# A change to a kernel

A Trainium2 kernel in Tile. Each change is traced through the code before it is run; then its result is given, and at the end why.

## The inputs

From the reference program:

~~~python
kernel_name = 'mk_conv_preact_d4_conv_nhwc32_5b8aab'
~~~

The reference program's inputs, by name, type and shape:

~~~text
x: float32 [1, 256, 256, 32]
L0_conv_ln_gamma: float32 [32]
L0_conv_ln_beta: float32 [32]
L0_conv_Wq: float32 [32, 256]
L0_conv_Wk: float32 [32, 256]
L0_conv_Wv: float32 [32, 256]
L0_conv_Wg: float32 [32, 256]
L0_conv_Wo: float32 [256, 32]
L0_conv_bo: float32 [32]
L3_conv_W_lat: float32 [32, 128]
L3_conv_b_lat: float32 [128]
L3_conv_W_cell: float32 [2, 256, 512]
L3_conv_b_cell: float32 [2, 512]
L3_conv_gn_gamma: float32 [2, 512]
L3_conv_gn_beta: float32 [2, 512]
L3_conv_W_out: float32 [128, 32]
L3_conv_b_out: float32 [32]
~~~

## The kernel

This version passes the check below.

~~~python
from contextlib import ExitStack
import numpy as np
import concourse.bass as bass
import concourse.tile as tile
from concourse import mybir
from concourse.masks import make_identity
from concourse._compat import with_exitstack
F32 = mybir.dt.float32
AF = mybir.ActivationFunctionType
ALU = mybir.AluOpType
AX = mybir.AxisListType
PSUM = bass.MemoryType.PSUM
S = 256
T = 256
C = 32
J = 4
NB = T // J
P = 128
H = 128
L = 2
D = 256
GN_EPS = 1e-5
LN_EPS = 1e-5
SOBEL_EPS = 1e-6
CELL_EPS = 1e-5
K_GN, K_CEN, K_AVG, K_SOBEL = 0, 1, 2, 3
NK = 3 + 10
def _constants():
    eye = np.eye(C)
    group = np.kron(np.ones((J, J)), np.kron(np.eye(C // 2), np.ones((2, 2)))) / (2 * J)
    avg = np.kron(np.eye(J), np.full((C, C), 1.0 / C))
    cen = np.eye(P) - avg
    pool = np.zeros((T, T))
    for w in range(T):
        near = [v for v in (w - 1, w, w + 1) if 0 <= v < T]
        pool[w, near] = 1.0 / len(near)
    diff = np.eye(T, k=-1) - np.eye(T, k=1)
    smooth = np.eye(T, k=-1) + 2 * np.eye(T) + np.eye(T, k=1)
    mats = [group, cen, avg]
    for op in (diff @ pool, smooth @ pool):
        op = op / 12.0
        for out_b, in_b in ((1, 0), (1, 1), (1, 2), (0, 0), (NB - 1, NB - 1)):
            part = op[out_b * J : out_b * J + J, in_b * J : in_b * J + J]
            mats.append(np.kron(part.T, eye))
    return np.ascontiguousarray(np.stack(mats, axis=1).astype(np.float32))
@with_exitstack
def net_kernel(
    ctx: ExitStack,
    tc: tile.TileContext,
    x: bass.AP,
    ln_gamma: bass.AP,
    ln_beta: bass.AP,
    w_v: bass.AP,
    w_g: bass.AP,
    w_o: bass.AP,
    b_o: bass.AP,
    w_lat: bass.AP,
    b_lat: bass.AP,
    w_cell: bass.AP,
    b_cell: bass.AP,
    gn_gamma: bass.AP,
    gn_beta: bass.AP,
    w_out: bass.AP,
    b_out: bass.AP,
    consts: bass.AP,
    out: bass.AP,
):
    nc = tc.nc
    x_nat = x.rearrange("b (h p) w c -> p (b h) w c", p=P)
    out_nat = out.rearrange("b (h p) w c -> p (b h) w c", p=P)
    cp = ctx.enter_context(tc.tile_pool(name="const", bufs=1))
    big = ctx.enter_context(tc.tile_pool(name="big", bufs=1))
    small = ctx.enter_context(tc.tile_pool(name="small", bufs=2))
    second = ExitStack()
    big2 = second.enter_context(tc.tile_pool(name="big2", bufs=1))
    xa = big.tile([P, NB, S], F32, name="xa")
    xb = big2.tile([P, NB, S], F32, name="xb")
    ident = cp.tile([P, P], F32, name="ident")
    make_identity(nc, ident)
    kt = cp.tile([P, NK, P], F32, name="kt")
    nc.scalar.dma_start(out=kt, in_=consts)
    def eps_tile(value, name):
        t = cp.tile([P, 1], F32, name=name)
        nc.gpsimd.memset(t, value)
        return t
    gn_eps = eps_tile(GN_EPS, "gn_eps")
    ln_eps = eps_tile(LN_EPS, "ln_eps")
    sobel_eps = eps_tile(SOBEL_EPS, "sobel_eps")
    def per_channel(v, name):
        t = cp.tile([P, 1], F32, name=name)
        for j in range(J):
            nc.gpsimd.dma_start(out=t[j * C : (j + 1) * C, :], in_=v.rearrange("(c o) -> c o", o=1))
        return t
    gamma4 = per_channel(ln_gamma, "gamma4")
    beta4 = per_channel(ln_beta, "beta4")
    bo4 = per_channel(b_o, "bo4")
    bout4 = per_channel(b_out, "bout4")
    def four_times(w, n, name):
        t = cp.tile([P, n], F32, name=name)
        for j in range(J):
            nc.gpsimd.dma_start(out=t[j * C : (j + 1) * C, :], in_=w)
        return t
    wv4 = four_times(w_v, D, "wv4")
    wg4 = four_times(w_g, D, "wg4")
    wo = cp.tile([P, D // P, C], F32, name="wo")
    nc.gpsimd.dma_start(out=wo, in_=w_o.rearrange("(k p) c -> p k c", p=P))
    NST = NB // 2
    def new_stats():
        return small.tile([P, NST, nc.vector.BN_STATS_DIM], F32, name="stats")
    def group_norm(stats, psum):
        mv = small.tile([P, nc.vector.BN_AGGR_DIM], F32, name="mv")
        nc.vector.bn_aggr(mv, stats)
        pm = psum.tile([P, 1], F32, name="pm", tag="pm", bufs=1)
        nc.tensor.matmul(pm, lhsT=kt[:, K_GN, :], rhs=mv[:, 0:1], start=True, stop=True)
        mean = small.tile([P, 1], F32, name="mean")
        nc.vector.tensor_copy(mean, pm)
        d = small.tile([P, 1], F32, name="d")
        nc.vector.tensor_sub(d, mv[:, 0:1], mean)
        q = small.tile([P, 1], F32, name="q")
        nc.vector.scalar_tensor_tensor(q, d, d, mv[:, 1:2], ALU.mult, ALU.add)
        pv = psum.tile([P, 1], F32, name="pv", tag="pm", bufs=1)
        nc.tensor.matmul(pv, lhsT=kt[:, K_GN, :], rhs=q, start=True, stop=True)
        std = small.tile([P, 1], F32, name="std")
        nc.scalar.activation(std, pv, AF.Sqrt, bias=gn_eps)
        scale = small.tile([P, 1], F32, name="scale")
        nc.vector.reciprocal(scale, std)
        bias = small.tile([P, 1], F32, name="bias")
        nc.vector.scalar_tensor_tensor(bias, mean, -1.0, scale, ALU.mult, ALU.mult)
        return scale, bias
    stats = new_stats()
    WL = 32
    with tc.tile_pool(name="nat", bufs=3) as natp, tc.tile_pool(
        name="ps_in", bufs=4, space=PSUM
    ) as ps_in:
        for w0 in range(0, T, WL):
            nat = natp.tile([P, 2, WL, C], F32, name="nat")
            for h in range(2):
                nc.sync.dma_start(out=nat[:, h], in_=x_nat[:, h, w0 : w0 + WL, :])
            for b2 in range(WL // (2 * J)):
                pt = ps_in.tile([P, 2, 2, P], F32, name="pt")
                for b in range(2):
                    for h in range(2):
                        lo = (b2 * 2 + b) * J
                        nc.tensor.transpose(
                            pt[:, b, h, :],
                            nat[:, h, lo : lo + J, :].rearrange("p w c -> p (w c)"),
                            ident,
                        )
                blk = w0 // J + b2 * 2
                dst = xa[:, blk : blk + 2, :].rearrange("p b s -> p (b s)")
                nc.scalar.copy(dst, pt.rearrange("p b h s -> p (b h s)"))
                nc.vector.bn_stats(stats[:, blk // 2, :], dst)
        gn = group_norm(stats, ps_in)
    KS = NST // 4
    pairs = [(g * KS + ks, g, ks) for ks in range(KS) for g in range(4)]
    def pair(t, k):
        return t[:, 2 * k : 2 * k + 2, :].rearrange("p b s -> p (b s)")
    with tc.tile_pool(name="ln", bufs=4) as lnp:
        avg = lnp.tile([P, KS, KS, J], F32, name="avg", bufs=1)
        nc.gpsimd.memset(avg, 0.0)
        for ks in range(KS):
            nc.gpsimd.tensor_copy(avg[:, ks, ks, :], kt[:, K_AVG, 0:P:C])
        spread = lnp.tile([P, KS * J, C], F32, name="spread", bufs=1)
        for g in range(4):
            rows = slice(g * C, (g + 1) * C)
            nc.gpsimd.tensor_copy(
                spread[rows], ident[rows, rows].unsqueeze(2).to_broadcast([C, KS * J, C])
            )
        rstd = lnp.tile([P, 2 * S], F32, name="rstd", bufs=1)
        with tc.tile_pool(name="ps_ln", bufs=6, space=PSUM) as ps_ln, tc.tile_pool(
            name="ps_var", bufs=1, space=PSUM
        ) as ps_var:
            cen = lnp.tile([P, P], F32, name="cen", bufs=1)
            nc.vector.tensor_scalar(cen, kt[:, K_CEN, :], gn[0], None, ALU.mult)
            pcb = ps_var.tile([P, 1], F32, name="pcb")
            nc.tensor.matmul(pcb, lhsT=kt[:, K_CEN, :], rhs=gn[1], start=True, stop=True)
            cb = lnp.tile([P, 1], F32, name="cb", bufs=1)
            nc.vector.tensor_copy(cb, pcb)
            pvar = ps_var.tile([P, 2 * S], F32, name="pvar")
            sqs = {}
            def variance(k, g, ks):
                nc.tensor.matmul(
                    pvar[g * C : (g + 1) * C, :],
                    lhsT=avg[:, ks].rearrange("p k j -> p (k j)"),
                    rhs=sqs.pop(k),
                    start=ks == 0,
                    stop=ks == KS - 1,
                )
            for i, (k, g, ks) in enumerate(pairs):
                pc = ps_ln.tile([P, 2 * S], F32, name="pc")
                nc.tensor.matmul(pc, lhsT=cen, rhs=pair(xa, k), start=True, stop=True)
                sqs[k] = lnp.tile([P, 2 * S], F32, name="sq", bufs=10)
                nc.scalar.activation(sqs[k], pc, AF.Square, bias=cb)
                nc.vector.tensor_scalar(pair(xb, k), pc, cb, None, ALU.add)
                if g == 3 and ks:
                    for q in pairs[i - 7 : i - 3]:
                        variance(*q)
            for q in pairs[-4:]:
                variance(*q)
            std = lnp.tile([P, 2 * S], F32, name="std", bufs=1)
            nc.scalar.activation(std, pvar, AF.Sqrt, bias=ln_eps)
            nc.vector.reciprocal(rstd, std)
        with tc.tile_pool(name="ps_sp", bufs=8, space=PSUM) as ps_sp:
            for k, g, ks in pairs:
                rows = slice(g * C, (g + 1) * C)
                pb = ps_sp.tile([P, 2 * S], F32, name="pb")
                nc.tensor.matmul(
                    pb,
                    lhsT=spread[rows, ks * J : (ks + 1) * J, :].rearrange("p j c -> p (j c)"),
                    rhs=rstd[rows, :],
                    start=True,
                    stop=True,
                )
                nc.vector.tensor_mul(pair(xb, k), pair(xb, k), pb)
                nc.gpsimd.tensor_scalar(
                    pair(xb, k), pair(xb, k), gamma4, beta4, ALU.mult, ALU.add
                )
    stats = new_stats()
    with tc.tile_pool(name="at", bufs=3) as atp, tc.tile_pool(
        name="ps_g", bufs=4, space=PSUM
    ) as ps_g, tc.tile_pool(name="ps_v", bufs=4, space=PSUM) as ps_v:
        gates, gated = {}, {}
        def inner(w, u, j, ps):
            i, half = divmod(u, 2)
            k = pairs[i][0]
            rows = slice(j * C, (j + 1) * C)
            mn = xb[rows, 2 * k : 2 * k + 2, :].rearrange("p b s -> p (b s)")
            nc.tensor.matmul(
                ps, lhsT=w[rows, half * P : (half + 1) * P], rhs=mn, start=True, stop=True
            )
            return ps
        def gate(u):
            pgs = [
                inner(wg4, u, j, ps_g.tile([P, 2 * S], F32, name="pg")) for j in range(J)
            ]
            for j, pg in enumerate(pgs):
                gates[u, j] = sg = atp.tile([P, 2 * S], F32, name="sg", bufs=8)
                nc.scalar.activation(sg, pg, AF.Sigmoid)
        def value(u):
            pvs = [
                inner(wv4, u, j, ps_v.tile([P, 2 * S], F32, name="pv")) for j in range(J)
            ]
            for j, pv in enumerate(pvs):
                gated[u, j] = o = atp.tile([P, 2 * S], F32, name="o", bufs=17)
                nc.vector.tensor_mul(o, pv, gates.pop((u, j)))
        def project(i):
            po = ps_g.tile([P, 2 * S], F32, name="pg")
            for half in range(2):
                for j in range(J):
                    nc.tensor.matmul(
                        po[j * C : (j + 1) * C, :],
                        lhsT=wo[:, half, :],
                        rhs=gated.pop((2 * i + half, j)),
                        start=half == 0,
                        stop=half == 1,
                    )
            dst = pair(xa, pairs[i][0])
            nc.vector.scalar_tensor_tensor(dst, po, bo4, dst, ALU.add, ALU.add)
            nc.vector.bn_stats(stats[:, i, :], dst)
        with tc.manual_schedule():
            gate(0)
            for i in range(NST):
                value(2 * i)
                gate(2 * i + 1)
                value(2 * i + 1)
                if i + 1 < NST:
                    gate(2 * i + 2)
                if i >= 1:
                    project(i - 1)
            project(NST - 1)
    with tc.tile_pool(name="ps_gn", bufs=1, space=PSUM) as ps_gn:
        gn = group_norm(stats, ps_gn)
    RING = 8
    Q = P // 2
    def sobel_layer(src, dst, scale, bias):
        stats = new_stats()
        stack = ExitStack()
        kp = stack.enter_context(tc.tile_pool(name="sobk", bufs=1))
        sp = stack.enter_context(tc.tile_pool(name="sob", bufs=2))
        ps_s = stack.enter_context(tc.tile_pool(name="ps_s", bufs=3, space=PSUM))
        ps_c = stack.enter_context(tc.tile_pool(name="ps_c", bufs=2, space=PSUM))
        along = [kp.tile([P, RING, S], F32, name="sh"), kp.tile([P, RING, S], F32, name="dh")]
        pps = [kp.tile([P, 2, S + 2], F32, name=f"pp{i}") for i in range(2)]
        for pp in pps:
            nc.gpsimd.memset(pp[:, :, 0 : S + 2 : S + 1], 0.0)
        v = {}
        def flat(t):
            return t.rearrange("p b s -> p (b s)")
        def ring(k):
            b = 2 * k % RING
            return slice(b, b + 2)
        def normalize(k):
            for key, t in (
                ("xp", ps_c.tile([P, 2, S], F32, name="xp")),
                ("xn", sp.tile([P, 2, S], F32, name="xn")),
            ):
                v[key, k] = t
                nc.scalar.activation(
                    flat(t), pair(src, k), AF.Identity, scale=scale, bias=bias
                )
        def twos(k):
            u = v["u", k] = sp.tile([P, 2, S - 1], F32, name="u")
            xn, xp = v.pop(("xn", k)), v["xp", k]
            nc.vector.tensor_add(u, xn[:, :, 0 : S - 1], xp[:, :, 1:S])
        def ends(k):
            nc.scalar.mul(
                pps[k % 2][:, :, 1 : S + 1 : S - 1], v["u", k][:, :, 0 : S - 1 : S - 2], 1.5
            )
        def threes(k):
            u, xp = v.pop(("u", k)), v.pop(("xp", k))
            nc.vector.tensor_add(pps[k % 2][:, :, 2:S], u[:, :, 0 : S - 2], xp[:, :, 2:S])
        def fours(k):
            pp = pps[k % 2]
            w = v["v", k] = sp.tile([P, 2, S + 1], F32, name="v")
            nc.vector.tensor_add(w, pp[:, :, 0 : S + 1], pp[:, :, 1 : S + 2])
        def smooth(k):
            w = v.pop(("v", k))
            nc.gpsimd.tensor_add(along[0][:, ring(k), :], w[:, :, 0:S], w[:, :, 1 : S + 1])
        def difference(k):
            pp = pps[k % 2]
            nc.gpsimd.tensor_sub(along[1][:, ring(k), :], pp[:, :, 0:S], pp[:, :, 2 : S + 2])
        def centre(k, which):
            pg = v["pg", which, k] = ps_s.tile([P, 2, S], F32, name=f"pg{which}")
            k0 = K_SOBEL + 5 * which
            b = 2 * k % RING
            if 0 < k < NST - 1:
                nc.tensor.matmul(
                    flat(pg),
                    lhsT=kt[:, k0 + 1, :],
                    rhs=flat(along[which][:, ring(k), :]),
                    start=True,
                    stop=False,
                )
                return
            for i in range(2):
                m = 3 if 2 * k + i == 0 else 4 if 2 * k + i == NB - 1 else 1
                nc.tensor.matmul(
                    pg[:, i, :],
                    lhsT=kt[:, k0 + m, :],
                    rhs=along[which][:, b + i, :],
                    start=i == 0,
                    stop=False,
                )
        def edges(k, which):
            pg = v["pg", which, k]
            k0 = K_SOBEL + 5 * which
            sides = []
            for m, first, rows, cols in (
                (0, 2 * k - 1, slice(Q, P), slice(0, Q)),
                (2, 2 * k + 1, slice(0, Q), slice(Q, P)),
            ):
                blocks = [(n, n - first) for n in (first, first + 1) if 0 <= n < NB]
                parts = []
                if len(blocks) == 2 and (first + 1) % RING:
                    b = first % RING
                    parts.append((flat(along[which][rows, b : b + 2, :]), flat(pg[cols])))
                else:
                    for n, i in blocks:
                        parts.append((along[which][rows, n % RING, :], pg[cols, i, :]))
                sides.append([(kt[rows, k0 + m, cols], rhs, out) for rhs, out in parts])
            while any(sides):
                for side in sides:
                    if side:
                        w, rhs, out = side.pop(0)
                        nc.tensor.matmul(out, lhsT=w, rhs=rhs, start=False, stop=not side)
        def square(k, which):
            pg = flat(v["pg", which, k])
            sq = pg if which else sp.tile([P, 2 * S], F32, name="sq")
            v["sq", which, k] = sq
            nc.scalar.activation(sq, pg, AF.Square)
        def total(k):
            ss = v["ss", k] = sp.tile([P, 2 * S], F32, name="ss")
            nc.vector.tensor_add(ss, v.pop(("sq", 0, k)), v["sq", 1, k])
        def root(k):
            mag = v["mag", k] = v.pop(("sq", 1, k))
            nc.scalar.activation(mag, v.pop(("ss", k)), AF.Sqrt, bias=sobel_eps)
        def residual(k):
            nc.vector.tensor_add(pair(dst, k), pair(src, k), v.pop(("mag", k)))
        def statistics(k):
            nc.vector.bn_stats(stats[:, k, :], pair(dst, k))
        every = 4.0
        parts = [
            (-1.45, normalize, ()),
            (0.0, twos, ()),
            (0.66, ends, ()),
            (0.66, threes, ()),
            (1.32, fours, ()),
            (1.4, difference, ()),
            (2.05, smooth, ()),
            (2.6 + 4.0, centre, (1,)),
            (3.46 + 4.0, centre, (0,)),
            (0.3 + 8.0, edges, (1,)),
            (1.35 + 8.0, edges, (0,)),
            (1.5 + 8.0, square, (1,)),
            (2.5 + 8.0, square, (0,)),
            (3.2 + 8.0, total, ()),
            (0.0 + 12.0, root, ()),
            (1.98 + 12.0, residual, ()),
            (2.6 + 12.0, statistics, ()),
        ]
        todo = [
            (k * every + when, k, part, args) for k in range(NST) for when, part, args in parts
        ]
        todo.sort(key=lambda e: e[:2])
        with tc.manual_schedule():
            for _, k, part, args in todo:
                part(k, *args)
        stack.close()
        with tc.tile_pool(name="ps_n", bufs=1, space=PSUM) as ps_n:
            return group_norm(stats, ps_n)
    gn = sobel_layer(xa, xb, *gn)
    gn = sobel_layer(xb, xa, *gn)
    second.close()
    lw = ctx.enter_context(tc.tile_pool(name="lw", bufs=1))
    weights, plain = recurrent_weights(
        tc, lw, kt, ident, bout4, gn, w_lat, b_lat, w_cell, b_cell, gn_gamma, gn_beta, w_out
    )
    with tc.If(plain > 0) as arms:
        recurrence(tc, xa, out_nat, ident, weights, True)
    with arms.Else():
        recurrence(tc, xa, out_nat, ident, weights, False)
KX = C + 1
X1 = 64
def recurrent_weights(
    tc, lw, kt, ident, bout4, gn, w_lat, b_lat, w_cell, b_cell, gn_gamma, gn_beta, w_out
):
    nc = tc.nc
    G = 4 * H
    stack = ExitStack()
    tmp = stack.enter_context(tc.tile_pool(name="lwt", bufs=1))
    wc = lw.tile([P, L, 2, G], F32, name="wc")
    for l in range(L):
        nc.scalar.dma_start(out=wc[:, l], in_=w_cell[l].rearrange("(k p) m -> p k m", p=P))
    wm = tmp.tile([P, L * 2 * 4], F32, name="wm")
    wcg = wc.rearrange("p l k (g m) -> p (l k g) m", g=4)
    nc.vector.tensor_reduce(wm, wcg, AX.X, ALU.add)
    nc.vector.tensor_scalar_mul(wm, wm, 1.0 / H)
    for i in range(L * 2 * 4):
        nc.vector.tensor_scalar(wcg[:, i, :], wcg[:, i, :], wm[:, i : i + 1], None, ALU.subtract)
    bc = tmp.tile([KX, L, G], F32, name="bc")
    nc.gpsimd.memset(bc, 0.0)
    nc.scalar.dma_start(out=bc[C : C + 1], in_=b_cell.rearrange("(o l) m -> o l m", o=1))
    bm = tmp.tile([KX, L * 4], F32, name="bm")
    bcg = bc.rearrange("p l (g m) -> p (l g) m", g=4)
    nc.vector.tensor_reduce(bm, bcg, AX.X, ALU.add)
    nc.vector.tensor_scalar_mul(bm, bm, 1.0 / H)
    for i in range(L * 4):
        nc.vector.tensor_scalar(bcg[:, i, :], bcg[:, i, :], bm[:, i : i + 1], None, ALU.subtract)
    lat = tmp.tile([KX, H], F32, name="lat")
    nc.scalar.dma_start(out=lat[0:C, :], in_=w_lat)
    nc.scalar.dma_start(out=lat[C:KX, :], in_=b_lat.rearrange("(o p) -> o p", o=1))
    wout = lw.tile([P, C], F32, name="wout")
    nc.scalar.dma_start(out=wout, in_=w_out)
    gb = tmp.tile([1, 2, L * G], F32, name="gb")
    nc.scalar.dma_start(out=gb[:, 0, :], in_=gn_gamma.rearrange("(o l) m -> o (l m)", o=1))
    nc.scalar.dma_start(out=gb[:, 1, :], in_=gn_beta.rearrange("(o l) m -> o (l m)", o=1))
    off = tmp.tile([1, 2, L * G], F32, name="off")
    nc.vector.tensor_scalar(off[:, 0, :], gb[:, 0, :], 1.0, None, ALU.is_equal)
    nc.vector.tensor_scalar(off[:, 1, :], gb[:, 1, :], 0.0, None, ALU.is_equal)
    least = tmp.tile([1, 1], F32, name="least")
    nc.vector.tensor_reduce(least, off.rearrange("p k m -> p (k m)"), AX.X, ALU.min)
    flag = tmp.tile([1, 1], mybir.dt.int32, name="flag")
    nc.vector.tensor_copy(flag, least)
    plain = nc.values_load(flag, min_val=0, max_val=1)
    gam = lw.tile([P, L, G], F32, name="gam")
    bet = lw.tile([P, L, G], F32, name="bet")
    ones = tmp.tile([1, P], F32, name="ones")
    nc.gpsimd.memset(ones, 1.0)
    fx = lw.tile([P, L, G], F32, name="fx")
    e4 = lw.tile([P, P], F32, name="e4")
    nc.gpsimd.memset(e4, 0.0)
    cst4 = lw.tile([P, 1], F32, name="cst4")
    with tc.tile_pool(name="ps_w", bufs=2, space=PSUM) as ps_w:
        for i, dst in enumerate((gam, bet)):
            for l in range(L):
                pb = ps_w.tile([P, G], F32, name="pb")
                nc.tensor.matmul(
                    pb, lhsT=ones, rhs=gb[:, i, l * G : (l + 1) * G], start=True, stop=True
                )
                nc.scalar.copy(dst[:, l, :], pb)
        latt = tmp.tile([P, KX], F32, name="latt")
        pl = ps_w.tile([P, KX], F32, name="pl", bufs=1)
        nc.tensor.transpose(pl, lat, ident[:KX, :KX])
        nc.scalar.copy(latt, pl)
        lat4 = tmp.tile([P, J, C], F32, name="lat4")
        wout4 = tmp.tile([P, J, C], F32, name="wout4")
        for j in range(J):
            nc.vector.tensor_copy(lat4[:, j, :], latt[:, 0:C])
            nc.vector.tensor_copy(wout4[:, j, :], wout)
        sb = tmp.tile([KX, X1 + KX], F32, name="sb")
        nc.gpsimd.memset(sb, 0.0)
        for m in (0, X1):
            nc.gpsimd.memset(sb[C:KX, m + C : m + KX], 1.0)
            nc.vector.tensor_scalar(sb[0:C, m : m + C], ident[0:C, 0:C], gn[0][0:C], None, ALU.mult)
            nc.vector.tensor_copy(sb[0:C, m + C : m + KX], gn[1][0:C])
        for l in range(L):
            pf = ps_w.tile([KX, G], F32, name="pb")
            nc.tensor.matmul(pf, lhsT=latt, rhs=wc[:, l, 0, :], start=True, stop=True)
            nc.vector.tensor_add(bc[:, l, :], bc[:, l, :], pf)
            pg = ps_w.tile([X1 + KX, G], F32, name="pb")
            nc.tensor.matmul(pg, lhsT=sb, rhs=bc[:, l, :], start=True, stop=True)
            nc.scalar.copy(fx[0 : X1 + KX, l, :], pg)
        pe = ps_w.tile([P, C], F32, name="pe", bufs=1)
        nc.tensor.matmul(
            pe, lhsT=lat4.rearrange("p j c -> p (j c)"), rhs=wout, start=True, stop=True
        )
        for j in range(J):
            rows = slice(j * C, (j + 1) * C)
            nc.vector.tensor_copy(e4[rows, rows], pe[rows, :])
        nc.vector.tensor_add(e4, e4, ident)
        pk = ps_w.tile([P, 1], F32, name="pk", bufs=1)
        nc.tensor.matmul(pk, lhsT=e4, rhs=gn[1], start=True, stop=False)
        nc.tensor.matmul(
            pk,
            lhsT=wout4.rearrange("p j c -> p (j c)"),
            rhs=latt[:, C:KX],
            start=False,
            stop=True,
        )
        nc.vector.tensor_add(cst4, pk, bout4)
        nc.vector.scalar_tensor_tensor(e4, e4, gn[0], ident, ALU.mult, ALU.add)
    stack.close()
    return (wc, fx, gam, bet, e4, cst4, wout), plain
PERIOD = 8.82
PLAN = {
    (0, 0): dict(m=0.0, sq=1.64, rd=2.4, pw=3.16, nz=4.25, sg=5.29, tg=5.72, fc=5.89, ig=6.1, c=6.55),
    (0, 1): dict(m=4.5, sq=6.14, rd=6.81, pw=7.57, nz=8.66, sg=9.61, tg=10.04, fc=10.21, ig=10.51),
    (1, 0): dict(x=10.17, i=11.42, m=12.42, sq=13.58, rd=14.3, pw=15.16, nz=16.47, sg=17.22, tg=17.65),
    (1, 1): dict(x=14.22, i=15.64, m=16.74, sq=17.9, rd=18.71, pw=19.48, nz=20.88, sg=21.63, tg=22.06),
}
PLAN[0, 0].update(th=6.9, h=7.43, T=7.8, e=8.27)
PLAN[0, 1].update(c=10.96, th=11.31, h=11.84, T=12.3, e=12.68)
PLAN[1, 0].update(fc=17.82, ig=18.1, c=18.45, th=19.07, h=19.56, T=20.12, e=20.48)
PLAN[1, 1].update(fc=22.23, ig=22.51, c=22.86, th=23.57, h=23.97, T=24.34, e=24.75)
EMIT = 27.36
def recurrence(tc, xa, out_nat, ident, weights, plain):
    nc = tc.nc
    wc, fx, gam, bet, e4, cst4, wout = weights
    XT = 2
    NX = 3
    ctx = ExitStack()
    kp = ctx.enter_context(tc.tile_pool(name="keep", bufs=1))
    mhalf = kp.tile([P, 4], F32, name="mhalf")
    nc.gpsimd.memset(mhalf, -0.5)
    xts = []
    for i in range(NX):
        xt = kp.tile([P, XT, J, S], F32, name=f"xt{i}")
        for p in (0, X1):
            nc.gpsimd.memset(xt[p + C : p + KX], 1.0)
        xts.append(xt)
    sqs = {}
    for l in range(L):
        for h in range(2):
            sqs[l, h] = kp.tile([P, 4, H + 1], F32, name=f"sq{l}{h}")
            nc.gpsimd.memset(sqs[l, h][:, :, H : H + 1], CELL_EPS)
    up = ctx.enter_context(tc.tile_pool(name="unit", bufs=5))
    sp = ctx.enter_context(tc.tile_pool(name="state", bufs=2))
    hp = ctx.enter_context(tc.tile_pool(name="hid", bufs=10))
    op = ctx.enter_context(tc.tile_pool(name="outp", bufs=2))
    ps_zz = ctx.enter_context(tc.tile_pool(name="ps_zz", bufs=1, space=PSUM))
    ps_h = ctx.enter_context(tc.tile_pool(name="ps_h", bufs=2, space=PSUM))
    ps_x = ctx.enter_context(tc.tile_pool(name="ps_x", bufs=1, space=PSUM))
    v = {}
    todo = []
    def at(when, what, *args):
        todo.append((when, len(todo), what, args))
    def load(k):
        dst = xts[k % NX]
        for p in (0, X1):
            for j in range(J):
                nc.sync.dma_start(
                    out=dst[p : p + C, :, j, :],
                    in_=xa[j * C : (j + 1) * C, k * XT : (k + 1) * XT, :],
                )
    def project(l, h, t):
        if t >= T:
            return
        zz = v["zz", l, h] = ps_zz.tile([P, 4 * H], F32, name=f"zz{l}{h}")
        blk, j = divmod(t, J)
        rows = slice(l * X1, l * X1 + KX)
        x = xts[blk // XT % NX][rows, blk % XT, j, h * P : (h + 1) * P]
        nc.tensor.matmul(zz, lhsT=x, rhs=fx[rows, l, :], start=True, stop=l == 0 and t == 0)
    def one(name, l, h, t):
        seqs = slice(h * P, (h + 1) * P)
        get = lambda k: v[k, l, h]
        gates = lambda x, g: x[:, g * H : (g + 1) * H]
        four = lambda x: x.rearrange("p (g m) -> p g m", g=4)
        if name == "x":
            project(0, 1 - h, t + 1 + h)
            project(1, h, t)
        elif name == "i":
            nc.tensor.matmul(
                get("zz"), lhsT=v["hT", 0, t][:, seqs], rhs=wc[:, l, 0, :], start=False, stop=t == 0
            )
        elif name == "m":
            if t:
                nc.tensor.matmul(
                    get("zz"),
                    lhsT=v["hT", l, t - 1][:, seqs],
                    rhs=wc[:, l, 1, :],
                    start=False,
                    stop=True,
                )
        elif name == "sq":
            nc.scalar.activation(
                sqs[l, h][:, :, 0:H], four(get("zz")), AF.Square, scale=float(H**-0.5)
            )
        elif name == "rd":
            ve = v["ve", l, h] = up.tile([P, 4], F32, name="ve")
            nc.vector.tensor_reduce(ve, sqs[l, h], AX.X, ALU.add)
        elif name == "pw":
            rs = v["rs", l, h] = up.tile([P, 4], F32, name="rs")
            nc.gpsimd.tensor_tensor(rs, get("ve"), mhalf, ALU.pow)
        elif name == "nz":
            zn = v["zn", l, h] = up.tile([P, 4 * H], F32, name="zn")
            if plain:
                nc.vector.tensor_mul(
                    four(zn), four(get("zz")), get("rs").unsqueeze(2).to_broadcast([P, 4, H])
                )
                return
            for g in range(4):
                nc.vector.scalar_tensor_tensor(
                    gates(zn, g),
                    gates(get("zz"), g),
                    get("rs")[:, g : g + 1],
                    gates(gam[:, l, :], g),
                    ALU.mult,
                    ALU.mult,
                )
            nc.vector.tensor_add(zn, zn, bet[:, l, :])
        elif name == "sg":
            ga = v["ga", l, h] = up.tile([P, 4 * H], F32, name="ga")
            nc.scalar.activation(ga[:, 0 : 3 * H], get("zn")[:, 0 : 3 * H], AF.Sigmoid)
        elif name == "tg":
            nc.scalar.activation(gates(get("ga"), 3), gates(get("zn"), 3), AF.Tanh)
        elif name == "ig":
            c = v["cn", l, h] = sp.tile([P, H], F32, name=f"c{l}{h}")
            nc.vector.tensor_mul(c, gates(get("ga"), 0), gates(get("ga"), 3))
        elif name == "fc":
            if t:
                fc = v["fc", l, h] = up.tile([P, H], F32, name="fc")
                nc.gpsimd.tensor_mul(fc, gates(get("ga"), 1), get("c"))
        elif name == "c":
            c = get("cn")
            if t:
                nc.vector.tensor_add(c, c, get("fc"))
            v["c", l, h] = c
        elif name == "th":
            th = v["th", l, h] = up.tile([P, H], F32, name="th")
            nc.scalar.activation(th, get("c"), AF.Tanh)
        elif name == "h":
            hh = v["h", l, h] = up.tile([P, H], F32, name="h")
            nc.vector.tensor_mul(hh, gates(get("ga"), 2), get("th"))
        elif name == "T":
            pt = v["pt", l, h] = ps_h.tile([P, 4 * H], F32, name="pt")
            nc.tensor.transpose(pt[:, 0:P], get("h"), ident)
        elif name == "e":
            if h == 0:
                v["hT", l, t] = hp.tile([P, S], F32, name=f"hT{l}")
            copy = nc.scalar.copy if l else nc.vector.tensor_copy
            copy(v["hT", l, t][:, seqs], get("pt")[:, 0:P])
    def emit(blk, part):
        if part == 0:
            px = v["px"] = ps_x.tile([P, S], F32, name="px")
            nc.tensor.matmul(px, lhsT=e4, rhs=xa[:, blk, :], start=True, stop=False)
        elif part < 1 + L:
            l = part - 1
            for j in range(J):
                nc.tensor.matmul(
                    v["px"][j * C : (j + 1) * C, :],
                    lhsT=wout,
                    rhs=v.pop(("hT", l, blk * J + j)),
                    start=False,
                    stop=l == L - 1,
                )
            if l == L - 1:
                fin = v["fin"] = op.tile([P, S], F32, name="fin")
                nc.scalar.activation(fin, v["px"], AF.Identity, bias=cst4)
        else:
            if blk % 4 == 0:
                v["st"] = op.tile([P, 2, 4, P], F32, name="st")
            st = v["st"]
            pf = ps_x.tile([P, 2, P], F32, name="pf")
            for half in range(2):
                nc.tensor.transpose(pf[:, half, :], v["fin"][:, half * P : (half + 1) * P], ident)
            nc.vector.tensor_copy(st[:, :, blk % 4, :], pf)
            if blk % 4 == 3:
                w0 = (blk - 3) * J
                for half in range(2):
                    nc.sync.dma_start(
                        out=out_nat[:, half, w0 : w0 + 4 * J, :].rearrange("p w c -> p (w c)"),
                        in_=st[:, half].rearrange("p b m -> p (b m)"),
                    )
    for k in range(NB // XT):
        at(((k - NX + 1) * XT * J + 2.0) * PERIOD if k >= NX else -1e6, load, k)
    for h in range(2):
        at(-1e5, project, 0, h, 0)
    at(PLAN[1, 1]["x"] - PERIOD, project, 0, 0, 1)
    for t in range(T):
        for (l, h), ops in PLAN.items():
            for name, when in ops.items():
                at(t * PERIOD + when, one, name, l, h, t)
    for blk in range(NB):
        for part in range(L + 2):
            at((blk * J + J - 1 + part) * PERIOD + EMIT, emit, blk, part)
    todo.sort(key=lambda e: e[:2])
    with tc.manual_schedule():
        for _, _, what, args in todo:
            what(*args)
    ctx.close()
_INS = [
    "x",
    "L0_conv_ln_gamma",
    "L0_conv_ln_beta",
    "L0_conv_Wv",
    "L0_conv_Wg",
    "L0_conv_Wo",
    "L0_conv_bo",
    "L3_conv_W_lat",
    "L3_conv_b_lat",
    "L3_conv_W_cell",
    "L3_conv_b_cell",
    "L3_conv_gn_gamma",
    "L3_conv_gn_beta",
    "L3_conv_W_out",
    "L3_conv_b_out",
]
def kernel(**inputs):
    import concourse.bacc as bacc
    from concourse.bass_utils import run_bass_kernel_spmd
    nc = bacc.Bacc("TRN2", target_bir_lowering=False, num_devices=1)
    arrays, args = {}, []
    named = [(name, np.ascontiguousarray(inputs[name])) for name in _INS]
    for name, a in named + [("consts", _constants())]:
        arrays[f"in_{name}_dram"] = a
        args.append(
            nc.dram_tensor(
                f"in_{name}_dram", a.shape, mybir.dt.from_np(a.dtype), kind="ExternalInput"
            ).ap()
        )
    args.append(nc.dram_tensor("out_dram", (1, S, T, C), F32, kind="ExternalOutput").ap())
    with tile.TileContext(nc) as tc:
        net_kernel(tc, *args)
    r = run_bass_kernel_spmd(nc, [arrays], core_ids=[0])
    return r.results[0]["out_dram"]
~~~

## The check

Each version is built for the chip and then run in the instruction-level simulator with its race detector on. The run must end, and the outputs must be finite and agree with the reference within bounds. A version can fail by a data race, a semaphore race, a deadlock, NaN or inf, wrong values, a read of memory that it has not written, or a refusal by the build. The simulator fills memory that was never written with NaN and refuses most reads of bytes that still belong to an earlier tile. Tile gives a tile its slot at its first write; tiles of one tag take their slots in the order in which the code first writes them, while other ready work may be reordered; a deadlock over slots is found when the kernel is built. The race detector takes semaphore waits and drains, with what follows from them, as order. Queue order serves between TensorE's matmuls and transposes, except in the row-tile case below; on another engine it does not order a compute instruction's write after an earlier compute instruction's read, whatever the distance. It also counts as data races, when nothing orders them, two engines on one PSUM bank and 32-partition quadrant, reads included; two matmuls from different row tiles of one tiling mode into one bank and quadrant; and two Pool instructions in which different Q7 cores both read or both write the same 16 partitions, the cores being counted from each operand's start partition. A wait on an engine's compute instruction covers its earlier compute instructions. Most reads of SBUF or PSUM bytes last written under another tensor's name are refused, padding included.

## Change 1, to the kernel above

~~~diff
--- before.py
+++ after.py
@@ -212,9 +212,14 @@
                     stop=True,
                 )
                 nc.vector.tensor_mul(pair(xb, k), pair(xb, k), pb)
-                nc.gpsimd.tensor_scalar(
-                    pair(xb, k), pair(xb, k), gamma4, beta4, ALU.mult, ALU.add
-                )
+                if g % 2 and ks % 4 < 3:
+                    nc.scalar.activation(
+                        pair(xb, k), pair(xb, k), AF.Identity, scale=gamma4, bias=beta4
+                    )
+                else:
+                    nc.gpsimd.tensor_scalar(
+                        pair(xb, k), pair(xb, k), gamma4, beta4, ALU.mult, ALU.add
+                    )
     stats = new_stats()
     with tc.tile_pool(name="at", bufs=3) as atp, tc.tile_pool(
         name="ps_g", bufs=4, space=PSUM
@@ -229,20 +234,19 @@
                 ps, lhsT=w[rows, half * P : (half + 1) * P], rhs=mn, start=True, stop=True
             )
             return ps
-        def gate(u):
-            pgs = [
-                inner(wg4, u, j, ps_g.tile([P, 2 * S], F32, name="pg")) for j in range(J)
-            ]
-            for j, pg in enumerate(pgs):
-                gates[u, j] = sg = atp.tile([P, 2 * S], F32, name="sg", bufs=8)
+        def together(values, gates_of):
+            pvs = {k: inner(wv4, *k, ps_v.tile([P, 2 * S], F32, name="pv")) for k in values}
+            pgs = {
+                k: inner(wg4, *k, ps_g.tile([P, 2 * S], F32, name="pg"))
+                for k in gates_of
+                if k[0] < 2 * NST
+            }
+            for k, pg in pgs.items():
+                gates[k] = sg = atp.tile([P, 2 * S], F32, name="sg", bufs=8)
                 nc.scalar.activation(sg, pg, AF.Sigmoid)
-        def value(u):
-            pvs = [
-                inner(wv4, u, j, ps_v.tile([P, 2 * S], F32, name="pv")) for j in range(J)
-            ]
-            for j, pv in enumerate(pvs):
-                gated[u, j] = o = atp.tile([P, 2 * S], F32, name="o", bufs=17)
-                nc.vector.tensor_mul(o, pv, gates.pop((u, j)))
+            for k, pv in pvs.items():
+                gated[k] = o = atp.tile([P, 2 * S], F32, name="o", bufs=17)
+                nc.vector.tensor_mul(o, pv, gates.pop(k))
         def project(i):
             po = ps_g.tile([P, 2 * S], F32, name="pg")
             for half in range(2):
@@ -254,20 +258,27 @@
                         start=half == 0,
                         stop=half == 1,
                     )
+            r = atp.tile([P, 2 * S], F32, name="r", bufs=2)
+            nc.scalar.activation(r, po, AF.Identity, bias=bo4)
             dst = pair(xa, pairs[i][0])
-            nc.vector.scalar_tensor_tensor(dst, po, bo4, dst, ALU.add, ALU.add)
-            nc.vector.bn_stats(stats[:, i, :], dst)
+            nc.gpsimd.tensor_add(dst, dst, r)
+        def statistics(i):
+            nc.vector.bn_stats(stats[:, i, :], pair(xa, pairs[i][0]))
         with tc.manual_schedule():
-            gate(0)
+            together((), [(0, j) for j in range(J)])
+            together((), [(1, j) for j in range(2)])
             for i in range(NST):
-                value(2 * i)
-                gate(2 * i + 1)
-                value(2 * i + 1)
-                if i + 1 < NST:
-                    gate(2 * i + 2)
+                for u in (2 * i, 2 * i + 1):
+                    if i >= 3 and u % 2:
+                        statistics(i - 3)
+                    together([(u, 0), (u, 1)], [(u + 1, 2), (u + 1, 3)])
+                    together([(u, 2), (u, 3)], [(u + 2, 0), (u + 2, 1)])
                 if i >= 1:
                     project(i - 1)
-            project(NST - 1)
+            for i in range(NST - 1, NST):
+                project(i)
+            for i in range(NST - 3, NST):
+                statistics(i)
     with tc.tile_pool(name="ps_gn", bufs=1, space=PSUM) as ps_gn:
         gn = group_norm(stats, ps_gn)
     RING = 8
~~~

### Trace

1. The hunks in order.
- Hunk 1 (LN tail): for g in {1, 3} with `ks % 4 < 3`, the scale and shift of `pair(xb, k)` moves from Pool to ScalarE. Buffers are `xb`, `gamma4` and `beta4`.
- Hunk 2: `gate` and `value` become `together(values, gates_of)`. Tags are `pg` (4 banks), `pv` (4 banks), `sg` (8 slots) and `o` (17 slots).
- Hunk 3: `project` gains tag `r` (2 slots of 2 KiB). ScalarE reads `po` and Pool adds into `xa`. `bn_stats` moves to `statistics(i)`, and the driving loop is rewritten.

2. Hunk 1. The new instruction is `nc.scalar.activation(pair(xb, k), pair(xb, k), AF.Identity, scale=gamma4, bias=beta4)`. It computes gamma·x + beta, the same value as the `tensor_scalar` with `ALU.mult, ALU.add`. The Trainium skill's ScalarE page gives func(scale·in + bias), with scale and bias as immediates or per-partition [128,1] pointers; both tiles are [P,1] F32.
Who writes the operands? `per_channel` fills all four 32-row parts by DMA, long before. The data is written by `nc.vector.tensor_mul(pair(xb, k), pair(xb, k), pb)`, another engine on the same tile, so Tile emits the wait.
Is any pair skipped or done twice? For ks=0, g=0 and 2 take Pool, g=1 and 3 take ScalarE; for ks=3 and ks=7 all four take Pool. The if/else takes one arm for each of the 32 pairs. Input and output are the same range in one instruction, element for element. This closes.

3. Readers of those bytes: `inner` reads `xb[rows, 2*k:2*k+2, :]` on TensorE. The last writer is now either ScalarE or Pool. Dependencies are tracked per tile access, so the wait follows whichever engine wrote. Neighbouring pairs are disjoint byte ranges. The operands of this Pool `tensor_scalar` all start at partition 0 and span 128, so in it each Q7 core keeps its own 16 partitions.

4. Hunk 2, key bookkeeping. NST = 64/2 = 32, so u runs from 0 to 63. Before the loop, gates exist for (0,0..3), (1,0) and (1,1): six keys.
- u=0, first call: values (0,0),(0,1), new gates (1,2),(1,3). Second call: values (0,2),(0,3), new gates (2,0),(2,1). Left: (1,0..3),(2,0),(2,1), six again.
- u=31: on entry (31,0..3),(32,0),(32,1). The first call adds (32,2),(32,3); the second adds (33,0),(33,1).
- u=62: adds (63,2),(63,3); (64,0) and (64,1) are dropped by `if k[0] < 2 * NST`.
- u=63: (64,2),(64,3),(65,0),(65,1) are dropped, and the four values pop (63,0..3), which exist.
Every `gates.pop(k)` finds its key, and none is left.

5. Do the 8 `sg` slots suffice? Inside a call the two sigmoids precede the multiplies. Live on entry: 6; after the sigmoids: 8; after the multiplies: 6. The bound is met exactly. At the second call of u=0 the ninth and tenth `sg` need the slots of (0,0) and (0,1), whose only reader is the `nc.vector.tensor_mul` of the previous call. That multiply depends on its `pv` matmul and an older sigmoid, all issued earlier. The wait points backwards, so there is no cycle.

6. PSUM. A [P, 512] F32 tile is 2 KiB, one bank; 4 + 4 = 8 banks, all of them, and the pool sizes are unchanged. First trips of `pg`: four for u=0, then two for (1,0),(1,1), which wait for the first sigmoids, issued before them on ScalarE. Each later call writes at most two `pg`. In a call, `pv` takes two of its four banks, so a bank comes back after the multiply two calls earlier.
`project` takes one `pg` slot; every earlier `pg` already has its reading sigmoid in the ScalarE stream ahead of it. `po` itself is read by `nc.scalar.activation(r, po, ...)`, issued before any later sigmoid. Since every slot wait points at an instruction earlier in the code and manual order keeps the queues in that order, no deadlock arises.

7. Does the shifted rotation put two row tiles into one bank unordered? `inner` uses row tile j for K=32, and `po` uses all 128 rows. One call's matmuls go to four distinct live tiles, hence four banks. A reused bank is first read out by ScalarE (`pg`, `po`) or VectorE (`pv`); the reader waited for the old matmul, and the new matmul waits for the reader. Order therefore runs through semaphores and not through queue order. Each bank is read by one engine only, after its writer.

8. `po` accumulation: for half=0 the four column slices use `start=True` in four different quadrants, and half=1 adds with `start=False`. `first_mm` clears per bank and quadrant, so the groups do not clear each other. This part is unaltered.

9. `o` slots. After i=0: 8 live. During i=1 the values of u=2 and u=3 bring 16, then `project(0)` frees 8. In steady state the peak is 16 of 17. At the end, `project(30)` runs inside i=31 and `project(31)` after the loop. Keys (2i+half, j) cover all eight tiles per i.

10. Hunk 3 values. Before: dst = (po + bo4) + dst. Now r = po + bo4 on ScalarE, then `nc.gpsimd.tensor_add(dst, dst, r)`. The order of additions is the same. Pool's operands are `xa` and `r`, both SBUF, so the ban on Pool touching PSUM is kept; ScalarE may read PSUM. `r` is fully written, 128 by 512, before Pool reads it. The third `r` waits for the first Pool add, issued earlier.
Old readers of `xa` (the centring matmuls and the first `bn_stats`) precede through tracked dependencies. Both Pool inputs start at partition 0, with matching cores.

11. Statistics coverage. In the loop `statistics(i - 3)` runs for i=3..31, once per i at odd u, giving 0..28. The tail gives 29, 30, 31. All 32 columns of `stats` are written once.
Is each issued after its project? `project(i-3)` is issued at the end of trip i-2, before trip i. For the tail, `project(31)` precedes. Could VectorE block a chain that the Pool add needs? The add for i-3 needs `r`, hence `po` and `o` multiplies, all earlier on VectorE. No cycle. `statistics` closes over the enclosing `stats`, reassigned before the pools open; the one inside `sobel_layer` is local to it.

12. Space. The `at` pool grows by 4 KiB: 16 + 34 + 4 = 54 KiB. `xa` and `xb` take 128 KiB; the constants are about 10 KiB (`kt` 6.5, `wv4` and `wg4` 2, the rest small); `small` is about 2 KiB. The total is near 194 KiB against about 208 usable. It fits by more than 10 KiB.

13. Later phase: `group_norm(stats, ps_gn)` reads `stats`, and `normalize` reads `xa`, now last written by Pool instead of VectorE. Both are tracked reads. `bn_aggr` merges equal-count columns, so their order does not matter.

14. Weighing: no fault was met. The riskiest new access is the exactly full `sg` rotation, closed by `gated[k] = o ...; nc.vector.tensor_mul(o, pv, gates.pop(k))` freeing two slots per call before the next two sigmoids. Next is the deferred `bn_stats`, closed by the lag of three trips and the tail loop. The forecast is a pass.

Verdict before the run: it passes the check (chance of passing: 93 in 100).

### Result

The version passed the check.

## Why change 1 passed

A near version deadlocked:

~~~text
DeadlockException: Deadlock detected!
Tile o_929 (needed by I-930, InstTensorTensor from kernel.py::249) is waiting for a slot of tag 'o' (without tag= or offset=, a tile's tag is its name) of pool 'at' (bufs=17); all of that tag's slots are held by o_799, o_801, o_815, o_817, o_831, o_833, o_847, o_849, o_863, o_865, o_879, o_881, o_895, o_897, o_911, o_913, o_927.
Tile sg_941 (needed by I-942, InstActivation from kernel.py::246) is waiting for a slot of tag 'sg' (without tag= or offset=, a tile's tag is its name) of pool 'at' (bufs=8); all of that tag's slots are held by sg_877, sg_891, sg_893, sg_907, sg_909, sg_923, sg_925, sg_939.
[cut]
~~~

From that version to this one:

~~~diff
--- before.py
+++ after.py
@@ -270,13 +270,13 @@
             for i in range(NST):
                 for u in (2 * i, 2 * i + 1):
-                    if i >= 4 and u % 2:
-                        statistics(i - 4)
+                    if i >= 3 and u % 2:
+                        statistics(i - 3)
                     together([(u, 0), (u, 1)], [(u + 1, 2), (u + 1, 3)])
                     together([(u, 2), (u, 3)], [(u + 2, 0), (u + 2, 1)])
-                if i >= 2:
-                    project(i - 2)
-            for i in range(NST - 2, NST):
+                if i >= 1:
+                    project(i - 1)
+            for i in range(NST - 1, NST):
                 project(i)
-            for i in range(NST - 4, NST):
+            for i in range(NST - 3, NST):
                 statistics(i)
     with tc.tile_pool(name="ps_gn", bufs=1, space=PSUM) as ps_gn:
~~~

The place most easily broken is the `o` rotation, with `bufs=17`. Each trip of the loop writes eight `o` tiles (two `u`, four `j` each), and only `project` pops them.

With `if i >= 1: project(i - 1)` trip 0 leaves 8 live, trip 1 raises this to 16, and `project(0)` frees 8. Every later trip peaks at 16, so each wait for a slot points at matmuls already issued.

The near version has `if i >= 2: project(i - 2)`. Trips 0 and 1 leave 16. In trip 2, (4, 0) takes slot 17 and (4, 1) needs an eighteenth, while `project(0)` comes only after all eight multiplies of that trip. Under `manual_schedule` it cannot move ahead.

The message shows this: 17 holders ending in `o_927`, with `o_929` waiting at the `InstTensorTensor`. The `sg_941` line follows. That multiply never reads its gate, so after (4, 0) frees one slot for `sg_939` the eight `sg` are full again. The changed lag of `statistics` has no part in the slot count. The rule comes from the code's counts and the message.

On a chip. No chip run of this version is shown, and a pass in the simulator leaves that open.

The trace in hindsight. Step 9 decided it: 8 live after trip 0, 16 in trip 1, a peak of 16 of 17, as the recount gives. Step 5 counted `sg` as 6, 8, 6, which also holds; the near run blocks on `sg` only behind the stuck `o`. The pass settles, for the simulator, the doubts over the full `sg` rotation, the `pg` and `pv` banks, the space sum and the delayed `bn_stats`. Step 14 ranked `sg` first and left the `o` count out of its ranking, while the near run broke on `o`.

To carry over. When a manually scheduled loop delays the consumer that frees a tag, count the tiles live just before that consumer in the first steady trip and compare with `bufs`; one more trip of lag here means 24 tiles against 17 slots.
